# A change to a kernel

A Trainium2 kernel in Tile. Each change is traced through the code before it is run; then its result is given, and at the end why.

## The inputs

From the reference program:

~~~python
kernel_name = 'mk_conv_attn_hybrid_d2_conv_nchw256_99c4c0'
~~~

The reference program's inputs, by name, type and shape:

~~~text
x: float32 [2, 256, 48, 48]
L0_conv_Wq: float32 [256, 256]
L0_conv_bq: float32 [256]
L0_conv_Wk: float32 [256, 256]
L0_conv_bk: float32 [256]
L0_conv_Wv: float32 [256, 256]
L0_conv_bv: float32 [256]
L0_conv_Wp: float32 [64, 2]
L0_conv_bp: float32 [64]
L0_conv_Wfc: float32 [2304, 256]
L0_conv_w1: float32 [256, 1, 3, 3]
L0_conv_w2: float32 [256, 1, 3, 3]
L0_conv_rate1: float32 []
L0_conv_rate2: float32 []
L1_attn_W_in: float32 [1160, 256]
L1_attn_conv_w: float32 [640, 4]
L1_attn_conv_b: float32 [640]
L1_attn_dt_bias: float32 [8]
L1_attn_A_log: float32 [8]
L1_attn_Dp: float32 [8]
L1_attn_gnorm_w: float32 [512]
L1_attn_norm_w: float32 [256]
L1_attn_W_out: float32 [256, 512]
L1_ffn_Wg: float32 [256, 8]
L1_ffn_bg: float32 [8]
L1_ffn_W1: float32 [8, 256, 1024]
L1_ffn_b1: float32 [8, 1024]
L1_ffn_W2: float32 [8, 1024, 256]
L1_ffn_b2: float32 [8, 256]
~~~

## The kernel

This version passes the check below. Parts that the changes do not touch are left out, as marked.

~~~python
from contextlib import ExitStack
import numpy as np
import concourse.bass as bass
import concourse.tile as tile
from concourse import mybir
from concourse._compat import with_exitstack
F32 = mybir.dt.float32
AF = mybir.ActivationFunctionType
ALU = mybir.AluOpType
AX = mybir.AxisListType
P = 128
B, C, H, W = 2, 256, 48, 48
N = H * W
NH = C // P
HD = 64
PAD = 3
HP = H + 2 * PAD
QR, QC = 8, 16
KR, KC = QR + 2 * PAD, QC + 2 * PAD
NKEY = KR * KC
KCH = ((0, 5), (5, 5), (10, 4))
NRB, NCB = H // QR, W // QC
NATT = 3
NEG = -3.0e38
DI, DS, SH = 512, 64, 8
CONV = DI + 2 * DS
NM = CONV // P
DPROJ = 2 * DI + 2 * DS + SH
NJ = 3
TB = NJ * P
NBLK = N // TB
E, HID = 8, 1024
NHC = HID // P
F32_EPS = float(np.finfo(np.float32).eps)
_VEC = {}
_n = 0
for _name, _k in (
    ("bq", NH), ("bk", NH), ("bp", 1), ("w1", NH * 9), ("w2", NH * 9), ("norm_w", NH),
    ("gnorm_w", DI // P), ("conv_w", NM * 4), ("conv_b", NM), ("b1", E * NHC),
):
    _VEC[_name] = (_n, _n + _k)
    _n += _k
NVEC = _n
_ROW = {}
_n = 0
for _name, _k in (
    ("bv", C), ("dt_bias", SH), ("A_log", SH), ("Dp", SH), ("bg", E), ("rate1", 1), ("rate2", 1),
):
    _ROW[_name] = (_n, _n + _k)
    _n += _k
NROW = _n
_CST = {}
_n = 0
for _name, _k in (
    ("ident", P), ("le", P), ("gt", P), ("group", P), ("amask", NKEY), ("rank", E),
):
    _CST[_name] = (_n, _n + _k)
    _n += _k
NCST = _n
def bcast(ap, axis, shape):
    return ap.unsqueeze(axis).to_broadcast(shape)
def together(*streams):
    streams = list(streams)
    while streams:
        for s in list(streams):
            if next(s, StopIteration) is StopIteration:
                streams.remove(s)
        yield
def interleave(*streams):
    for _ in together(*streams):
        pass
class Kernel:
    def __init__(self, ctx, tc, ins, out):
        self.ctx, self.tc, self.nc = ctx, tc, tc.nc
        self.ins, self.out = ins, out
    def pool(self, name, bufs, ctx=None, **kw):
        return (ctx or self.ctx).enter_context(self.tc.tile_pool(name=name, bufs=bufs, **kw))
    def bank(self):
        return self.ps.tile([P, 512], F32, tag="bank", name="bank")
    def banks(self):
        return self.ps2.tile([P, 2, 512], F32, tag="banks", name="banks")
    def setup(self):
        nc, ins = self.nc, self.ins
        self.ps = self.pool("ps", 4, space=bass.MemoryType.PSUM)
        self.ps2 = self.pool("ps2", 2, space=bass.MemoryType.PSUM)
        self.const = const = self.pool("const", 1)
        self.small = self.pool("small", 4)
        cst = const.tile([P, NCST], F32, name="cst")
        nc.sync.dma_start(cst, ins["cst"])
        vec = const.tile([P, NVEC], F32, name="vec")
        nc.sync.dma_start(vec, ins["vec"])
        row = const.tile([P, NROW], F32, name="row")
        nc.sync.dma_start(row, ins["row"].to_broadcast([P, NROW]))
        self.c = {k: cst[:, a:b] for k, (a, b) in _CST.items()}
        self.v = {k: vec[:, a:b] for k, (a, b) in _VEC.items()}
        self.r = {k: row[:, a:b] for k, (a, b) in _ROW.items()}
        self.ident = self.c["ident"]
        self.half = const.tile([P, 8], F32, name="half")
        nc.vector.memset(self.half, -0.5)
        self.ones = const.tile([P, DS], F32, name="ones")
        nc.vector.memset(self.ones, 1.0)
    def rsqrt(self, out, in_, eps, scale=1.0):
        nc = self.nc
        k = in_.shape[-1]
        t = self.small.tile([P, k], F32, tag=f"rs{k}", name="rs")
        nc.vector.tensor_scalar(t, in_, scale, eps, ALU.mult, ALU.add)
        nc.gpsimd.tensor_tensor(out, t, self.half[:, :k], ALU.pow)
    def layer0(self, ctx):
        nc, ins, v, r = self.nc, self.ins, self.v, self.r
        wts = self.pool("l0w", 1, ctx)
        self.xpp = self.pool("xpp", 1, ctx)
        self.att = self.pool("att", NATT, ctx)
        w = {}
        for k in ("Wq", "Wk", "Wv"):
            w[k] = wts.tile([P, NH, C], F32, name=k)
            nc.scalar.dma_start(w[k], ins[k].rearrange("(h p) o -> p h o", p=P))
        wp = wts.tile([2, P], F32, name="wp")
        nc.scalar.dma_start(wp, ins["Wp"])
        pos = self.xpp.tile([2, HP, HP], F32, tag="kp0", name="pos")
        nc.scalar.dma_start(pos, ins["pos"].rearrange("a (r c) -> a r c", r=HP))
        bq8 = wts.tile([P, NH], F32, name="bq8")
        nc.vector.tensor_scalar(bq8, v["bq"], HD ** -0.5, None, ALU.mult)
        bkp = wts.tile([P, NH], F32, name="bkp")
        nc.vector.tensor_scalar(bkp, v["bk"], v["bp"], None, ALU.add)
        w2r = wts.tile([P, NH * 9], F32, name="w2r")
        nc.vector.tensor_scalar(w2r, v["w2"], r["rate2"], None, ALU.mult)
        pe = wts.tile([P, HP, HP], F32, name="pe")
        for g in range(6):
            ps = self.bank()
            nc.tensor.matmul(ps[:, : 9 * HP], lhsT=wp, rhs=pos[:, 9 * g : 9 * g + 9, :], start=True, stop=True)
            nc.scalar.copy(pe[:, 9 * g : 9 * g + 9, :], ps[:, : 9 * HP].rearrange("p (r c) -> p r c", r=9))
        self.l0 = dict(w, bq8=bq8, bkp=bkp, w2r=w2r, pe=pe)
        for b in range(B):
            self.layer0_image(b)
            if b == 0:
                self.scale_weights()
    def group_norm(self, b, h):
        nc = self.nc
        x = self.x[b][:, h, :]
        st = self.small.tile([P, 6, 6], F32, tag="gst", name="gst")
        for i in range(6):
            nc.vector.bn_stats(st[:, i, :], x[:, i * 384 : (i + 1) * 384])
        mv = self.small.tile([P, 2], F32, tag="gmv", name="gmv")
        nc.vector.bn_aggr(mv, st)
        ps = self.bank()
        nc.tensor.matmul(ps[:, 0:1], lhsT=self.c["group"], rhs=mv[:, 0:1], start=True, stop=True)
        mean = self.small.tile([P, 1], F32, tag="gmean", name="gmean")
        nc.vector.tensor_copy(mean, ps[:, 0:1])
        d = self.small.tile([P, 1], F32, tag="gd", name="gd")
        nc.vector.tensor_sub(d, mv[:, 0:1], mean)
        vd = self.small.tile([P, 1], F32, tag="gvd", name="gvd")
        nc.vector.scalar_tensor_tensor(vd, d, d, mv[:, 1:2], ALU.mult, ALU.add)
        ps = self.bank()
        nc.tensor.matmul(ps[:, 0:1], lhsT=self.c["group"], rhs=vd, start=True, stop=True)
        rstd = self.small.tile([P, 1], F32, tag="grstd", name="grstd")
        self.rsqrt(rstd, ps[:, 0:1], 1e-5)
        xp = self.xpp.tile([P, HP, HP], F32, tag=f"xp{h}", name=f"xp{h}")
# ... lines 158 to 170 left out
    def conv_steps(self, b, xp):
        nc = self.nc
        def taps(o, i, w, off, first):
            for k in sorted(range(9), key=lambda k: k != 4):
                di, dj = k // 3 - 1, k % 3 - 1
                r0, r1 = max(0, -di), min(H, H - di)
                c0, c1 = max(0, -dj), min(W, W - dj)
                src = i[:, off + r0 + di : off + r1 + di, off + c0 + dj : off + c1 + dj]
                dst = o[:, r0:r1, c0:c1]
                if first and k == 4:
                    nc.vector.tensor_scalar(dst, src, w[:, k : k + 1], None, ALU.mult)
                else:
                    nc.vector.scalar_tensor_tensor(dst, src, w[:, k : k + 1], dst, ALU.mult, ALU.add)
                if k not in (0, 4):
                    yield
        for h in range(NH):
            cols = slice(9 * h, 9 * h + 9)
            hid = self.att.tile([P, H, W], F32, tag="hid", name="hid", bufs=1)
            yield from taps(hid, xp[h], self.v["w1"][:, cols], PAD, True)
# ... lines 190 to 192 left out
    def layer0_image(self, b):
        nc, l0 = self.nc, self.l0
        xp = [self.group_norm(b, h) for h in range(NH)]
        q, kp = [], []
        for h in range(NH):
            qh = self.xpp.tile([P, NRB, NCB, QR * QC], F32, tag=f"q{h}", name=f"q{h}")
# ... lines 199 to 213 left out
            kh = self.xpp.tile([P, HP, HP], F32, tag=f"kp{h}", name=f"kp{h}")
# ... lines 215 to 227 left out
        def blocks(first):
            for i in range(first, NRB * NCB, NATT):
                yield from self.attend(b, i // NCB, i % NCB, xp, q, kp)
        interleave(*[blocks(i) for i in range(NATT)], self.conv_steps(b, xp))
    def attend(self, b, rb, cb, xp, q, kp):
        nc, l0, att = self.nc, self.l0, self.att
        r0, c0 = rb * QR, cb * QC
        win = att.tile([P, NH, NKEY], F32, tag="win", name="win")
# ... lines 236 to 239 left out
        val = att.tile([P, len(KCH), C], F32, tag="val", name="val")
# ... lines 241 to 249 left out
        prob = att.tile([P, 4, NKEY], F32, tag="prob", name="prob")
        top = self.small.tile([P, 4], F32, tag="top", name="top")
# ... lines 252 to 265 left out
        ntop = self.small.tile([P, 4], F32, tag="ntop", name="ntop")
        nc.vector.tensor_scalar(ntop, top, -1.0, None, ALU.mult)
        den = self.small.tile([P, 4], F32, tag="den", name="den")
# ... lines 269 to 272 left out
        rden = self.small.tile([P, 4], F32, tag="rden", name="rden")
# ... lines 274 to 278 left out
        for h in range(NH):
            pt = att.tile([P, 2, len(KCH), P], F32, tag="pt", name="pt")
# ... lines 281 to 287 left out
            nc.scalar.copy(
                pt[:full, :, :2, :].rearrange("p j i q -> p j (i q)"), ps[:full, :, : 2 * P],
            )
            nc.scalar.copy(pt[:last, :, 2, :], ps[:last, :, 2 * P : 3 * P])
            yield
            po = self.bank()
            for j in range(2):
                a = 2 * h + j
                for i, (kr, nr) in enumerate(KCH):
                    nk = nr * KC
                    nc.tensor.matmul(
                        po[j * HD : (j + 1) * HD, :P], lhsT=val[:nk, i, a * HD : (a + 1) * HD], rhs=pt[:nk, j, i, :],
                        start=i == 0, stop=i == len(KCH) - 1,
                    )
            x = self.x[b][:, h, :].rearrange("p (r c) -> p r c", r=H)[:, r0 : r0 + QR, c0 : c0 + QC]
            nc.vector.tensor_tensor(x, po[:, :P].rearrange("p (r c) -> p r c", r=QR), x, ALU.add)
    def mamba(self, ctx):
        self.m = self.pool("m", 2, ctx)
        self.state, self.halo = {}, {}
        interleave(*[self.mamba_image(b) for b in range(B)])
    def mamba_weights(self):
        nc, ins, r = self.nc, self.ins, self.r
        wts = self.pool("l1w", 1)
        win = wts.tile([P, NH, DPROJ], F32, name="win")
        nc.sync.dma_start(win, ins["W_in"].rearrange("(h p) o -> p h o", p=P))
        wout = wts.tile([P, DI // P, C], F32, name="wout")
        nc.sync.dma_start(wout, ins["W_out"].rearrange("(h p) o -> p h o", p=P))
        wg = wts.tile([P, NH, E], F32, name="wg")
        nc.sync.dma_start(wg, ins["Wg"].rearrange("(h p) o -> p h o", p=P))
        b2 = wts.tile([E, C], F32, name="b2")
        nc.sync.dma_start(b2, ins["b2"])
        na = wts.tile([P, SH], F32, name="na")
        nc.scalar.activation(na, r["A_log"], AF.Exp)
        nc.vector.tensor_scalar(na, na, -1.0, None, ALU.mult)
        self.l1 = dict(win=win, wout=wout, wg=wg, b2=b2, na=na)
    def scale_weights(self):
        nc, l1, v = self.nc, self.l1, self.v
        for name, norm, n in (("win", "norm_w", NH), ("wout", "gnorm_w", DI // P)):
            for k in range(n):
                w = l1[name][:, k, :]
                nc.gpsimd.tensor_scalar(w, w, v[norm][:, k : k + 1], None, ALU.mult)
    def transposes(self, out, pieces, engine=None):
        nc = self.nc
        ps = self.bank()
        n = 0
        for piece in pieces:
            k = piece.shape[0]
            nc.tensor.transpose(ps[: piece.shape[-1], n : n + k], piece, self.ident[:k, :k])
            n += k
        (engine or nc.scalar.copy)(out, ps[:, :n])
    def halves(self, ap):
        return ap.rearrange("p (k q) -> p k q", k=NH)
    def residual(self, g, j):
        b, blk = divmod(g, NBLK)
        return self.x[b][:, :, blk * TB + j * P : blk * TB + (j + 1) * P]
    def layer_norm(self, t, eps):
        nc, small, nj = self.nc, self.small, len(t)
        st = small.tile([P, nj, 6], F32, tag=f"lst{nj}", name="lst")
        mv = small.tile([P, nj, 2], F32, tag=f"lmv{nj}", name="lmv")
        for j in range(nj):
            nc.vector.bn_stats(st[:, j, :], t[j])
            nc.vector.bn_aggr(mv[:, j, :], st[:, j, :])
        rstd = small.tile([P, nj], F32, tag=f"lrs{nj}", name="lrs")
        self.rsqrt(rstd, mv[:, :, 1], eps)
        return mv, rstd
    def project(self, ps, lhs, rhs):
        for k in range(NH):
            self.nc.tensor.matmul(ps, lhsT=lhs(k), rhs=rhs(k), start=k == 0, stop=k == NH - 1)
    def mamba_image(self, b):
        tail = iter(())
        for blk in range(NBLK):
            block = {}
            yield from together(self.mamba_front(b, blk, block), tail)
            tail = iter(())
            for j in range(NJ):
                yield from together(self.scan_chunk(b, blk, j, block), tail)
                tail = self.mamba_tail(b * NBLK + blk, j, block)
        yield from tail
    def mamba_front(self, b, blk, block):
        nc, l1, small = self.nc, self.l1, self.small
        t0 = blk * TB
        win = l1["win"]
        t = self.m.tile([P, NJ, C], F32, tag="al", name="t")
# ... lines 371 to 374 left out
        ms = small.tile([P, NJ], F32, tag="ms", name="ms")
        nc.vector.tensor_mul(ms, rs, rs)
        nc.vector.tensor_mul(ms, ms, mv[:, :, 1])
        rr = small.tile([P, NJ], F32, tag="rr", name="rr")
        self.rsqrt(rr, ms, F32_EPS)
        u = self.m.tile([P, NJ, C], F32, tag="mt", name="u")
# ... lines 381 to 391 left out
        xn = self.m.tile([P, NH, TB], F32, tag="xn", name="xn")
# ... lines 393 to 395 left out
        raw = self.m.tile([P, NM, TB + 3], F32, tag="raw", name="raw")
# ... lines 397 to 404 left out
        self.halo[b] = small.tile([P, NM, 3], F32, tag=f"halo{b}", name="halo", bufs=2)
        nc.vector.tensor_copy(self.halo[b], raw[:, :, TB : TB + 3])
        yield
        xc = self.m.tile([P, NM, TB], F32, tag="xc", name="xc")
# ... lines 409 to 419 left out
        ct = self.m.tile([DS, TB], F32, tag="ct", name="ct")
        nc.sync.dma_start(ct, xc[DS:P, NM - 1, :])
        z = self.m.tile([P, NJ, DI], F32, tag="z", name="z")
# ... lines 423 to 429 left out
        dt = small.tile([P, NJ, SH], F32, tag="dt", name="dt")
        nc.vector.tensor_tensor(
            dt, pd[:, : NJ * SH].rearrange("p (j s) -> p j s", j=NJ), bcast(self.r["dt_bias"], 1, [P, NJ, SH]), ALU.add
        )
        self.softplus(dt)
        a = small.tile([P, NJ, SH], F32, tag="a", name="a")
        nc.vector.tensor_tensor(a, dt, bcast(l1["na"], 1, [P, NJ, SH]), ALU.mult)
        lg = small.tile([P, NJ, E], F32, tag="lg", name="lg")
        block.update(xc=xc, bt=bt, ct=ct, z=z, dt=dt, a=a, lg=lg)
    def mamba_tail(self, g, j, block):
        nc, l1, small, lg, y = self.nc, self.l1, self.small, block["lg"], block["y", j]
        sq = self.m.tile([P, DI], F32, tag="yi", name="sq")
        ss = small.tile([P, 1], F32, tag="ss", name="ss")
        nc.scalar.activation(sq, y, AF.Square, accum_out=ss)
        rg = small.tile([P, 1], F32, tag="rg", name="rg")
        self.rsqrt(rg, ss, 1e-5, 1.0 / DI)
        yield
        yt = self.m.tile([P, DI // P, P], F32, tag="yt", name="yt")
        self.transposes(
            yt.rearrange("p k q -> p (k q)"), [y[:, k * P : (k + 1) * P] for k in range(DI // P)]
        )
        yield
        ps = self.bank()
        for k in range(DI // P):
            nc.tensor.matmul(
                ps[:, :C], lhsT=yt[:, k, :], rhs=l1["wout"][:, k, :], start=k == 0, stop=k == DI // P - 1
            )
        hj = self.residual(g, j)
        nc.vector.scalar_tensor_tensor(hj, self.halves(ps[:, :C]), rg, hj, ALU.mult, ALU.add)
        mv2, rs2 = self.layer_norm([hj], 1e-5)
        u2 = self.m.tile([P, C], F32, tag="yt", name="u2")
        nc.vector.tensor_scalar(self.halves(u2), hj, mv2[:, 0, 0:1], rs2, ALU.subtract, ALU.mult)
        yield
        u2t = self.u2t[g][:, :, j * P : (j + 1) * P]
        ps = self.bank()
        for k in range(NH):
            nc.tensor.transpose(ps[:, k * P : (k + 1) * P], u2[:, k * P : (k + 1) * P], self.ident)
        nc.scalar.copy(u2t, ps[:, :C].rearrange("p (k q) -> p k q", k=NH))
        yield
        ps = self.bank()
        self.project(ps[:, :E], lambda k: u2t[:, k, :], lambda k: l1["wg"][:, k, :])
        nc.vector.tensor_tensor(lg[:, j, :], ps[:, :E], self.r["bg"], ALU.add)
        if j == NJ - 1:
            self.gate(g, lg)
    def softplus(self, x):
        nc, small = self.nc, self.small
        e, w, c = (small.tile([P, NJ, SH], F32, tag=f"sp{k}", name=f"sp{k}") for k in range(3))
        nc.vector.tensor_scalar(e, x, -1.0, None, ALU.mult)
        nc.vector.tensor_tensor(e, e, x, ALU.min)
        nc.scalar.activation(e, e, AF.Exp)
        nc.vector.tensor_scalar(w, e, 1.0, None, ALU.add)
        nc.vector.tensor_scalar(c, w, -1.0, None, ALU.add)
        nc.vector.tensor_sub(c, e, c)
        nc.vector.reciprocal(e, w)
        nc.vector.tensor_mul(c, c, e)
        nc.scalar.activation(w, w, AF.Ln)
        nc.vector.tensor_add(w, w, c)
        nc.vector.scalar_tensor_tensor(x, x, 0.0, w, ALU.max, ALU.add)
    def scan_chunk(self, b, blk, j, block):
        xc, bt, ct, dt, a = (block[k] for k in ("xc", "bt", "ct", "dt", "a"))
        first = blk == 0 and j == 0
        nc, small, le, gt = self.nc, self.small, self.c["le"], self.c["gt"]
        cols = slice(j * P, (j + 1) * P)
        aj, dtj = a[:, j, :], dt[:, j, :]
        hp = lambda ap: ap.rearrange("p (s q) -> p s q", s=SH)
        al = self.m.tile([P, SH, P], F32, tag="al", name="al")
        nc.gpsimd.tensor_tensor(al, bcast(le, 1, [P, SH, P]), bcast(aj, 2, [P, SH, P]), ALU.mult)
        pg = self.bank()
        nc.tensor.matmul(pg[:, 0:P], lhsT=bt[:, cols], rhs=ct[:, cols], start=True, stop=True)
        nc.tensor.matmul(pg[:, P : P + SH], lhsT=le, rhs=aj, start=True, stop=True)
        nc.tensor.matmul(pg[:, P + SH : P + 2 * SH], lhsT=gt, rhs=aj, start=True, stop=True)
        nc.tensor.matmul(pg[:DS, P + 2 * SH : P + 3 * SH], lhsT=self.ones, rhs=aj, start=True, stop=True)
        nc.tensor.transpose(pg[:, 256 : 256 + DS], bt[:, cols], self.ident[:DS, :DS])
        gm = self.m.tile([P, P], F32, tag="gm", name="gm")
        nc.vector.tensor_tensor(gm, pg[:, 0:P], le, ALU.mult)
        ex = small.tile([P, 2 * SH], F32, tag="ex", name="ex")
        nc.scalar.activation(ex, pg[:, P : P + 2 * SH], AF.Exp)
        et = small.tile([DS, SH], F32, tag="et", name="et")
        nc.scalar.activation(et, pg[:DS, P + 2 * SH : P + 3 * SH], AF.Exp)
        btt = self.m.tile([P, DS], F32, tag="btt", name="btt")
        nc.scalar.copy(btt, pg[:, 256 : 256 + DS])
        xt = self.m.tile([P, DI], F32, tag="xt", name="xt")
        self.transposes(xt, [xc[:, k, cols] for k in range(DI // P)])
        xd = self.m.tile([P, DI], F32, tag="xd", name="xd")
        nc.vector.tensor_tensor(hp(xd), hp(xt), bcast(dtj, 2, [P, SH, HD]), ALU.mult)
        xw = self.m.tile([P, DI], F32, tag="xw", name="xw")
        nc.gpsimd.tensor_tensor(hp(xw), hp(xd), bcast(ex[:, SH:], 2, [P, SH, HD]), ALU.mult)
        yield
        pd = self.banks()
        for k in range(2):
            nc.tensor.matmul(
                pd[:, k, :], lhsT=gt, rhs=al[:, 4 * k : 4 * k + 4, :].rearrange("p s t -> p (s t)"),
                start=True, stop=True,
            )
        mt = self.m.tile([P, SH, P], F32, tag="mt", name="mt")
        nc.scalar.activation(mt.rearrange("p s t -> p (s t)"), pd.rearrange("p k t -> p (k t)"), AF.Exp)
        nc.vector.tensor_tensor(mt, mt, bcast(gm, 1, [P, SH, P]), ALU.mult)
        y = self.m.tile([P, DI], F32, tag="y", name="y", bufs=4)
        nc.gpsimd.tensor_tensor(hp(y), hp(xt), bcast(self.r["Dp"], 2, [P, SH, HD]), ALU.mult)
        yield
        old = self.state.get(b)
        if not first:
            ps = self.bank()
            nc.tensor.matmul(ps, lhsT=ct[:, cols], rhs=old, start=True, stop=True)
            yi = self.m.tile([P, DI], F32, tag="yi", name="yi")
            nc.vector.tensor_tensor(hp(yi), hp(ps), bcast(ex[:, :SH], 2, [P, SH, HD]), ALU.mult)
            nc.gpsimd.tensor_add(y, y, yi)
        pst = self.bank()
        nc.tensor.matmul(pst[:DS, :], lhsT=btt, rhs=xw, start=True, stop=True)
        state = self.state[b] = small.tile([DS, DI], F32, tag=f"state{b}", name="state", bufs=2)
        if first:
            nc.vector.tensor_copy(state, pst[:DS, :])
        else:
            nc.vector.tensor_tensor(hp(state), hp(old), bcast(et, 2, [DS, SH, HD]), ALU.mult)
            nc.vector.tensor_add(state, pst[:DS, :], state)
        yield
        py = self.bank()
        for s in range(SH):
            nc.tensor.matmul(
                py[:, s * HD : (s + 1) * HD], lhsT=mt[:, s, :], rhs=xd[:, s * HD : (s + 1) * HD], start=True, stop=True
            )
        nc.vector.tensor_add(y, py, y)
        nc.gpsimd.tensor_mul(y, y, block["z"][:, j, :])
        block["y", j] = y
    def gate(self, g, lg):
        nc, small = self.nc, self.small
        shape = [P, NJ, E]
        rank = bcast(self.c["rank"], 1, shape)
        def first_max(name, x):
            top = small.tile([P, NJ], F32, tag=f"top{name}", name="top")
            nc.vector.tensor_reduce(top, x, AX.X, ALU.max)
            oh = small.tile(shape, F32, tag=f"oh{name}", name="oh")
            nc.vector.tensor_tensor(oh, x, bcast(top, 2, shape), ALU.is_equal)
            nc.vector.tensor_tensor(oh, oh, rank, ALU.mult)
            pick = small.tile([P, NJ], F32, tag=f"pick{name}", name="pick")
            nc.vector.tensor_reduce(pick, oh, AX.X, ALU.max)
            nc.vector.tensor_tensor(oh, rank, bcast(pick, 2, shape), ALU.is_equal)
            return top, oh
        top1, oh1 = first_max("1", lg)
        rest = small.tile(shape, F32, tag="rest", name="rest")
        nc.vector.scalar_tensor_tensor(rest, oh1, NEG, lg, ALU.mult, ALU.add)
        top2, oh2 = first_max("2", rest)
        e = small.tile([P, NJ], F32, tag="ge", name="ge")
        nc.vector.tensor_sub(e, top2, top1)
        nc.scalar.activation(e, e, AF.Exp)
        s = small.tile([P, NJ], F32, tag="gs", name="gs")
        nc.vector.tensor_scalar(s, e, 1.0, None, ALU.add)
        nc.vector.reciprocal(s, s)
        w = self.w[g]
        nc.vector.tensor_tensor(oh2, oh2, bcast(e, 2, shape), ALU.mult)
        nc.vector.tensor_add(w, oh1, oh2)
        nc.vector.tensor_tensor(w, w, bcast(s, 2, shape), ALU.mult)
        for j in range(NJ):
            ps = self.bank()
            nc.tensor.transpose(ps[:E, 0:P], w[:, j, :], self.ident)
            wt = small.tile([E, P], F32, tag="wt", name="wt")
            nc.scalar.copy(wt, ps[:E, 0:P])
            ps = self.bank()
            nc.tensor.matmul(ps[:, :C], lhsT=wt, rhs=self.l1["b2"], start=True, stop=True)
            hj = self.residual(g, j)
            nc.vector.tensor_add(hj, self.halves(ps[:, :C]), hj)
    def experts(self, ctx):
        nc, ins = self.nc, self.ins
        wp = self.pool("ew", 2, ctx)
        hp = self.pool("eh", 2, ctx)
        for e in range(E):
            w1 = wp.tile([P, NH, HID], F32, tag="w1", name="w1")
            nc.sync.dma_start(w1, ins["W1"][e].rearrange("(k p) o -> p k o", p=P))
            w2 = wp.tile([P, NHC, C], F32, tag="w2", name="w2")
            nc.scalar.dma_start(w2, ins["W2"][e].rearrange("(k p) o -> p k o", p=P))
            for g in range(B * NBLK):
                hid = hp.tile([P, NHC, TB], F32, tag="hid", name="hid")
                for c in range(NHC):
                    ps = self.bank()
                    for k in range(NH):
                        nc.tensor.matmul(
                            ps[:, :TB], lhsT=w1[:, k, c * P : (c + 1) * P], rhs=self.u2t[g][:, k, :],
                            start=k == 0, stop=k == NH - 1,
                        )
                    nc.scalar.activation(
                        hid[:, c, :], ps[:, :TB], AF.Gelu, bias=self.v["b1"][:, e * NHC + c : e * NHC + c + 1]
                    )
                for j in range(NJ):
                    po = self.ps2.tile([P, 2, 512], F32, tag="banks", name="po")[:, 0, :C]
                    for c in range(NHC):
                        nc.tensor.matmul(
                            po, lhsT=hid[:, c, j * P : (j + 1) * P], rhs=w2[:, c, :], start=c == 0, stop=c == NHC - 1
                        )
                    hj = self.residual(g, j)
                    nc.vector.scalar_tensor_tensor(hj, self.halves(po), self.w[g][:, j, e : e + 1], hj, ALU.mult, ALU.add)
                if e == E - 1:
                    self.store(hp, g)
    def store(self, pool, g):
        b, blk = divmod(g, NBLK)
        for k in range(NH):
            o = pool.tile([P, TB], F32, tag="o", name="o")
            self.transposes(o, [self.residual(g, j)[:, k, :] for j in range(NJ)], self.nc.vector.tensor_copy)
            self.nc.sync.dma_start(self.out[b, k * P : (k + 1) * P, blk * TB : (blk + 1) * TB], o)
    def run(self):
        nc = self.nc
        self.setup()
        xpool = self.pool("x", 1)
        self.x = [xpool.tile([P, NH, N], F32, name=f"x{b}") for b in range(B)]
        for b in range(B):
            for h in range(NH):
                nc.sync.dma_start(self.x[b][:, h, :], self.ins["x"][b, h * P : (h + 1) * P, :])
        self.mamba_weights()
        with ExitStack() as l0:
            self.layer0(l0)
        up = self.pool("u2t", 1)
        self.u2t = [up.tile([P, NH, TB], F32, name=f"u2t{g}") for g in range(B * NBLK)]
        self.w = [up.tile([P, NJ, E], F32, name=f"w{g}") for g in range(B * NBLK)]
        with ExitStack() as l1:
            self.mamba(l1)
        with ExitStack() as ffn:
            self.experts(ffn)
@with_exitstack
def tile_kernel(ctx, tc, ins, out):
    Kernel(ctx, tc, ins, out).run()
def _constants():
    i = np.arange(P)
    le = (i[:, None] <= i[None, :]).astype(np.float32)
    group = np.where(i[:, None] // 8 == i[None, :] // 8, np.float32(1 / 8), np.float32(0)).astype(np.float32)
    q, key = np.arange(QR * QC), np.arange(NKEY)
    dr = key[None, :] // KC - q[:, None] // QC
    dc = key[None, :] % KC - q[:, None] % QC
    near = (dr >= 0) & (dr <= 2 * PAD) & (dc >= 0) & (dc <= 2 * PAD)
    amask = np.where(near, np.float32(0), np.float32(NEG))
    rank = np.tile(np.arange(E, 0, -1, dtype=np.float32), (P, 1))
    parts = {"ident": np.eye(P, dtype=np.float32), "le": le, "gt": np.ascontiguousarray(1 - le), "group": group,
             "amask": amask, "rank": rank}
    cst = np.concatenate([parts[k] for k in _CST], axis=1).astype(np.float32)
    lin = np.linspace(-1.0, 1.0, W, dtype=np.float32)
    loc = np.stack([np.tile(lin[None, :], (H, 1)), np.tile(lin[:, None], (1, W))])
    pos = np.pad(loc, ((0, 0), (PAD, PAD), (PAD, PAD)), mode="reflect").reshape(2, HP * HP)
    return {"cst": cst, "pos": np.ascontiguousarray(pos)}
def _arrays(i):
    i = {k: np.asarray(a) for k, a in i.items()}
    l0 = lambda k: i["L0_conv_" + k]
    at = lambda k: i["L1_attn_" + k]
    ff = lambda k: i["L1_ffn_" + k]
    cols = lambda a: a.reshape(-1, P).T
    taps = lambda a, k: a.reshape(-1, P, k).transpose(1, 0, 2).reshape(P, -1)
    vec = {
        "bq": cols(l0("bq")), "bk": cols(l0("bk")), "bp": cols(np.tile(l0("bp"), 2)),
        "w1": taps(l0("w1"), 9), "w2": taps(l0("w2"), 9), "norm_w": cols(at("norm_w")),
        "gnorm_w": cols(at("gnorm_w")), "conv_w": taps(at("conv_w"), 4), "conv_b": cols(at("conv_b")),
        "b1": cols(ff("b1")),
    }
    row = {
        "bv": l0("bv"), "dt_bias": at("dt_bias"), "A_log": at("A_log"), "Dp": at("Dp"), "bg": ff("bg"),
        "rate1": l0("rate1").reshape(1), "rate2": l0("rate2").reshape(1),
    }
    out = {
        "x": i["x"].reshape(B, C, N),
        "Wq": l0("Wq").T, "Wk": l0("Wk").T, "Wv": l0("Wv").T,
        "Wp": np.tile(l0("Wp").T, (1, 2)),
        "W_in": at("W_in").T, "W_out": at("W_out").T,
        "Wg": ff("Wg"), "W1": ff("W1"), "W2": ff("W2"), "b2": ff("b2"),
        "vec": np.concatenate([vec[k] for k in _VEC], axis=1),
        "row": np.concatenate([row[k] for k in _ROW])[None, :],
        **_constants(),
    }
    return {k: np.ascontiguousarray(a) for k, a in out.items()}
def kernel(**inputs):
    import concourse.bacc as bacc
    from concourse.bass_utils import run_bass_kernel_spmd
    arrays = _arrays(inputs)
    nc = bacc.Bacc("TRN2", target_bir_lowering=False, num_devices=1)
    ins = {
        k: nc.dram_tensor(f"in_{k}", a.shape, mybir.dt.from_np(a.dtype), kind="ExternalInput").ap()
        for k, a in arrays.items()
    }
    out = nc.dram_tensor("out", (B, C, N), F32, kind="ExternalOutput").ap()
    with tile.TileContext(nc) as tc:
        tile_kernel(tc, ins, out)
    r = run_bass_kernel_spmd(nc, [{f"in_{k}": a for k, a in arrays.items()}], core_ids=[0])
    return r.results[0]["out"].reshape(B, C, H, W)
~~~

## The check

Each version is built for the chip and then run in the instruction-level simulator with its race detector on. The run must end, and the outputs must be finite and agree with the reference within bounds. A version can fail by a data race, a semaphore race, a deadlock, NaN or inf, wrong values, a read of memory that it has not written, or a refusal by the build. The simulator fills memory that was never written with NaN and refuses most reads of bytes that still belong to an earlier tile. Tile gives a tile its slot at its first write; tiles of one tag take their slots in the order in which the code first writes them, while other ready work may be reordered; a deadlock over slots is found when the kernel is built.

## Change 1, to the kernel above

~~~diff
--- before.py
+++ after.py
@@ -5,6 +5,7 @@
 from concourse import mybir
 from concourse._compat import with_exitstack
 F32 = mybir.dt.float32
+I32 = mybir.dt.int32
 AF = mybir.ActivationFunctionType
 ALU = mybir.AluOpType
 AX = mybir.AxisListType
@@ -31,12 +32,17 @@
 NBLK = N // TB
 E, HID = 8, 1024
 NHC = HID // P
+TR = 256
+CAP = B * N
+NT = 2 * B * N // TR + E - 1
+NROWS = E * CAP + (E - 1) * TR
+WCOL = NH * HID + NHC * C + NHC + C
 F32_EPS = float(np.finfo(np.float32).eps)
 _VEC = {}
 _n = 0
 for _name, _k in (
     ("bq", NH), ("bk", NH), ("bp", 1), ("w1", NH * 9), ("w2", NH * 9), ("norm_w", NH),
-    ("gnorm_w", DI // P), ("conv_w", NM * 4), ("conv_b", NM), ("b1", E * NHC),
+    ("gnorm_w", DI // P), ("conv_w", NM * 4), ("conv_b", NM),
 ):
     _VEC[_name] = (_n, _n + _k)
     _n += _k
@@ -53,6 +59,7 @@
 _n = 0
 for _name, _k in (
     ("ident", P), ("le", P), ("gt", P), ("group", P), ("amask", NKEY), ("rank", E),
+    ("base", E), ("thr", CAP // TR), ("tri", E * E), ("tid", NT),
 ):
     _CST[_name] = (_n, _n + _k)
     _n += _k
@@ -97,7 +104,7 @@
         self.ident = self.c["ident"]
         self.half = const.tile([P, 8], F32, name="half")
         nc.vector.memset(self.half, -0.5)
-        self.ones = const.tile([P, DS], F32, name="ones")
+        self.ones = const.tile([P, P], F32, name="ones")
         nc.vector.memset(self.ones, 1.0)
     def rsqrt(self, out, in_, eps, scale=1.0):
         nc = self.nc
@@ -314,12 +321,10 @@
         nc.sync.dma_start(wout, ins["W_out"].rearrange("(h p) o -> p h o", p=P))
         wg = wts.tile([P, NH, E], F32, name="wg")
         nc.sync.dma_start(wg, ins["Wg"].rearrange("(h p) o -> p h o", p=P))
-        b2 = wts.tile([E, C], F32, name="b2")
-        nc.sync.dma_start(b2, ins["b2"])
         na = wts.tile([P, SH], F32, name="na")
         nc.scalar.activation(na, r["A_log"], AF.Exp)
         nc.vector.tensor_scalar(na, na, -1.0, None, ALU.mult)
-        self.l1 = dict(win=win, wout=wout, wg=wg, b2=b2, na=na)
+        self.l1 = dict(win=win, wout=wout, wg=wg, na=na)
     def scale_weights(self):
         nc, l1, v = self.nc, self.l1, self.v
         for name, norm, n in (("win", "norm_w", NH), ("wout", "gnorm_w", DI // P)):
@@ -457,10 +462,11 @@
         hj = self.residual(g, j)
         nc.vector.scalar_tensor_tensor(hj, self.halves(ps[:, :C]), rg, hj, ALU.mult, ALU.add)
         mv2, rs2 = self.layer_norm([hj], 1e-5)
-        u2 = self.m.tile([P, C], F32, tag="yt", name="u2")
+        u2 = self.m.tile([P, C], F32, tag="u2", name="u2", bufs=2 * NJ + 2)
+        block["u2", j] = u2
         nc.vector.tensor_scalar(self.halves(u2), hj, mv2[:, 0, 0:1], rs2, ALU.subtract, ALU.mult)
         yield
-        u2t = self.u2t[g][:, :, j * P : (j + 1) * P]
+        u2t = self.m.tile([P, NH, P], F32, tag="u2t", name="u2t")
         ps = self.bank()
         for k in range(NH):
             nc.tensor.transpose(ps[:, k * P : (k + 1) * P], u2[:, k * P : (k + 1) * P], self.ident)
@@ -470,7 +476,7 @@
         self.project(ps[:, :E], lambda k: u2t[:, k, :], lambda k: l1["wg"][:, k, :])
         nc.vector.tensor_tensor(lg[:, j, :], ps[:, :E], self.r["bg"], ALU.add)
         if j == NJ - 1:
-            self.gate(g, lg)
+            self.gate(g, lg, [block["u2", i] for i in range(NJ)])
     def softplus(self, x):
         nc, small = self.nc, self.small
         e, w, c = (small.tile([P, NJ, SH], F32, tag=f"sp{k}", name=f"sp{k}") for k in range(3))
@@ -498,7 +504,7 @@
         nc.tensor.matmul(pg[:, 0:P], lhsT=bt[:, cols], rhs=ct[:, cols], start=True, stop=True)
         nc.tensor.matmul(pg[:, P : P + SH], lhsT=le, rhs=aj, start=True, stop=True)
         nc.tensor.matmul(pg[:, P + SH : P + 2 * SH], lhsT=gt, rhs=aj, start=True, stop=True)
-        nc.tensor.matmul(pg[:DS, P + 2 * SH : P + 3 * SH], lhsT=self.ones, rhs=aj, start=True, stop=True)
+        nc.tensor.matmul(pg[:DS, P + 2 * SH : P + 3 * SH], lhsT=self.ones[:, :DS], rhs=aj, start=True, stop=True)
         nc.tensor.transpose(pg[:, 256 : 256 + DS], bt[:, cols], self.ident[:DS, :DS])
         gm = self.m.tile([P, P], F32, tag="gm", name="gm")
         nc.vector.tensor_tensor(gm, pg[:, 0:P], le, ALU.mult)
@@ -551,7 +557,7 @@
         nc.vector.tensor_add(y, py, y)
         nc.gpsimd.tensor_mul(y, y, block["z"][:, j, :])
         block["y", j] = y
-    def gate(self, g, lg):
+    def gate(self, g, lg, u2):
         nc, small = self.nc, self.small
         shape = [P, NJ, E]
         rank = bcast(self.c["rank"], 1, shape)
@@ -569,61 +575,132 @@
         rest = small.tile(shape, F32, tag="rest", name="rest")
         nc.vector.scalar_tensor_tensor(rest, oh1, NEG, lg, ALU.mult, ALU.add)
         top2, oh2 = first_max("2", rest)
-        e = small.tile([P, NJ], F32, tag="ge", name="ge")
-        nc.vector.tensor_sub(e, top2, top1)
-        nc.scalar.activation(e, e, AF.Exp)
-        s = small.tile([P, NJ], F32, tag="gs", name="gs")
-        nc.vector.tensor_scalar(s, e, 1.0, None, ALU.add)
-        nc.vector.reciprocal(s, s)
         w = self.w[g]
-        nc.vector.tensor_tensor(oh2, oh2, bcast(e, 2, shape), ALU.mult)
-        nc.vector.tensor_add(w, oh1, oh2)
-        nc.vector.tensor_tensor(w, w, bcast(s, 2, shape), ALU.mult)
+        nc.vector.tensor_sub(w[:, :, 1], top2, top1)
+        nc.scalar.activation(w[:, :, 1], w[:, :, 1], AF.Exp)
+        nc.vector.tensor_scalar(w[:, :, 0], w[:, :, 1], 1.0, None, ALU.add)
+        nc.vector.reciprocal(w[:, :, 0], w[:, :, 0])
+        nc.vector.tensor_mul(w[:, :, 1], w[:, :, 1], w[:, :, 0])
+        cnt = small.tile(shape, F32, tag="cnt", name="cnt")
+        nc.vector.tensor_add(cnt, oh1, oh2)
+        ps = self.bank()
+        flat = cnt.rearrange("p j e -> p (j e)")
+        nc.tensor.matmul(ps[:, 0 : NJ * E], lhsT=self.c["le"], rhs=flat, start=True, stop=True)
+        nc.tensor.matmul(ps[:, NJ * E : 2 * NJ * E], lhsT=self.ones, rhs=flat, start=True, stop=True)
+        place = small.tile(shape, F32, tag="place", name="place")
         for j in range(NJ):
-            ps = self.bank()
-            nc.tensor.transpose(ps[:E, 0:P], w[:, j, :], self.ident)
-            wt = small.tile([E, P], F32, tag="wt", name="wt")
-            nc.scalar.copy(wt, ps[:E, 0:P])
-            ps = self.bank()
-            nc.tensor.matmul(ps[:, :C], lhsT=wt, rhs=self.l1["b2"], start=True, stop=True)
-            hj = self.residual(g, j)
-            nc.vector.tensor_add(hj, self.halves(ps[:, :C]), hj)
+            nc.vector.tensor_add(place[:, j, :], ps[:, j * E : (j + 1) * E], self.taken)
+            nc.vector.tensor_add(self.taken, ps[:, (NJ + j) * E : (NJ + j + 1) * E], self.taken)
+        rowf = small.tile([P, NJ, 2], F32, tag="rowf", name="rowf")
+        for k, oh in enumerate((oh1, oh2)):
+            nc.vector.tensor_tensor(oh, oh, place, ALU.mult)
+            nc.vector.tensor_reduce(rowf[:, :, k], oh, AX.X, ALU.add)
+        rows = self.rows[g]
+        nc.vector.tensor_copy(rows, rowf)
+        for j in range(NJ):
+            for k in range(2):
+                nc.gpsimd.indirect_dma_start(
+                    self.xs, bass.IndirectOffsetOnAxis(ap=rows[:, j, k : k + 1], axis=0), u2[j], None
+                )
+    def plan(self):
+        nc, small = self.nc, self.small
+        n, k, tri, tid = P, CAP // TR, self.c["tri"], self.c["tid"]
+        rows = small.tile([n, E], F32, tag="prows", name="prows", bufs=1)
+        nc.vector.tensor_sub(rows, self.taken, self.c["base"])
+        full = small.tile([n, E, k], F32, tag="pfull", name="pfull", bufs=1)
+        nc.vector.tensor_tensor(full, bcast(rows, 2, [n, E, k]), bcast(self.c["thr"], 1, [n, E, k]), ALU.is_gt)
+        tiles = small.tile([n, E], F32, tag="ptiles", name="ptiles", bufs=1)
+        nc.vector.tensor_reduce(tiles, full, AX.X, ALU.add)
+        sums = small.tile([n, E, E], F32, tag="psums", name="psums", bufs=1)
+        nc.vector.tensor_tensor(sums, bcast(tiles, 1, [n, E, E]), tri.rearrange("p (a b) -> p a b", a=E), ALU.mult)
+        end = small.tile([n, E], F32, tag="pend", name="pend", bufs=1)
+        nc.vector.tensor_reduce(end, sums, AX.X, ALU.add)
+        shape = [n, NT, E]
+        done = small.tile(shape, F32, tag="pdone", name="pdone", bufs=1)
+        nc.vector.tensor_tensor(done, bcast(tid, 2, shape), bcast(end, 1, shape), ALU.is_ge)
+        which = small.tile([n, NT], F32, tag="pwhich", name="pwhich", bufs=1)
+        nc.vector.tensor_reduce(which, done, AX.X, ALU.add)
+        nc.vector.tensor_tensor(done, done, bcast(end, 1, shape), ALU.mult)
+        begin = small.tile([n, NT], F32, tag="pbegin", name="pbegin", bufs=1)
+        nc.vector.tensor_reduce(begin, done, AX.X, ALU.max)
+        nc.vector.tensor_sub(begin, tid, begin)
+        nc.vector.tensor_scalar(begin, begin, float(TR), None, ALU.mult)
+        nc.vector.scalar_tensor_tensor(begin, which, float(CAP), begin, ALU.mult, ALU.add)
+        nc.vector.tensor_scalar(which, which, float(E - 1), float(P), ALU.min, ALU.mult)
+        where = small.tile([n, 2, NT], I32, tag="pwhere", name="pwhere", bufs=1)
+        nc.vector.tensor_copy(where[:, 0, :], begin)
+        nc.vector.tensor_copy(where[:, 1, :], which)
+        return where
+    def value(self, ap, engines, most):
+        loads, v = self.nc.values_load_multi_w_load_instructions(
+            ap, engines, min_val=0, max_val=most, bass_reorder=False,
+            skip_runtime_bounds_check_because="plan() computes it from counts that sum to 2 B N",
+        )
+        for i in loads:
+            self.tc.keep_in_program_order(i)
+        return v[0]
     def experts(self, ctx):
         nc, ins = self.nc, self.ins
         wp = self.pool("ew", 2, ctx)
         hp = self.pool("eh", 2, ctx)
-        for e in range(E):
-            w1 = wp.tile([P, NH, HID], F32, tag="w1", name="w1")
-            nc.sync.dma_start(w1, ins["W1"][e].rearrange("(k p) o -> p k o", p=P))
-            w2 = wp.tile([P, NHC, C], F32, tag="w2", name="w2")
-            nc.scalar.dma_start(w2, ins["W2"][e].rearrange("(k p) o -> p k o", p=P))
-            for g in range(B * NBLK):
-                hid = hp.tile([P, NHC, TB], F32, tag="hid", name="hid")
+        where = self.plan()
+        sp = [mybir.EngineType.SP]
+        def fetch(i):
+            row = self.value(where[0:1, 0, i : i + 1], sp, NROWS - TR)
+            part = self.value(where[0:1, 1, i : i + 1], sp, (E - 1) * P)
+            x = hp.tile([P, TR // P, C], F32, tag="ex", name="ex")
+            nc.sync.dma_start(x, self.xs[bass.ds(row, TR), :].rearrange("(j p) c -> p j c", p=P))
+            wt = wp.tile([P, WCOL], F32, tag="wt", name="wt")
+            self.tc.keep_in_program_order(nc.sync.dma_start(wt, ins["We"][bass.ds(part, P), :]))
+            return row, x, wt
+        fetched = [fetch(i) for i in range(2)]
+        for i in range(NT):
+            row, x, wt = fetched[i]
+            w1 = wt[:, : NH * HID].rearrange("p (k o) -> p k o", k=NH)
+            w2 = wt[:, NH * HID : NH * HID + NHC * C].rearrange("p (k o) -> p k o", k=NHC)
+            b1, b2 = wt[:, WCOL - C - NHC : WCOL - C], wt[:, WCOL - C :]
+            xt = hp.tile([P, NH, TR], F32, tag="ext", name="ext")
+            self.transposes(
+                xt.rearrange("p k q -> p (k q)"),
+                [x[:, j, k * P : (k + 1) * P] for k in range(NH) for j in range(TR // P)], nc.vector.tensor_copy,
+            )
+            hid = hp.tile([P, NHC, TR], F32, tag="hid", name="hid")
+            for c in range(NHC):
+                ps = self.bank()
+                for k in range(NH):
+                    nc.tensor.matmul(
+                        ps[:, :TR], lhsT=w1[:, k, c * P : (c + 1) * P], rhs=xt[:, k, :],
+                        start=k == 0, stop=k == NH - 1,
+                    )
+                nc.scalar.activation(hid[:, c, :], ps[:, :TR], AF.Gelu, bias=b1[:, c : c + 1])
+            y = hp.tile([P, TR // P, C], F32, tag="ey", name="ey")
+            for j in range(TR // P):
+                po = self.ps2.tile([P, 2, 512], F32, tag="banks", name="po")[:, 0, :C]
                 for c in range(NHC):
-                    ps = self.bank()
-                    for k in range(NH):
-                        nc.tensor.matmul(
-                            ps[:, :TB], lhsT=w1[:, k, c * P : (c + 1) * P], rhs=self.u2t[g][:, k, :],
-                            start=k == 0, stop=k == NH - 1,
-                        )
-                    nc.scalar.activation(
-                        hid[:, c, :], ps[:, :TB], AF.Gelu, bias=self.v["b1"][:, e * NHC + c : e * NHC + c + 1]
-                    )
-                for j in range(NJ):
-                    po = self.ps2.tile([P, 2, 512], F32, tag="banks", name="po")[:, 0, :C]
-                    for c in range(NHC):
-                        nc.tensor.matmul(
-                            po, lhsT=hid[:, c, j * P : (j + 1) * P], rhs=w2[:, c, :], start=c == 0, stop=c == NHC - 1
-                        )
-                    hj = self.residual(g, j)
-                    nc.vector.scalar_tensor_tensor(hj, self.halves(po), self.w[g][:, j, e : e + 1], hj, ALU.mult, ALU.add)
-                if e == E - 1:
-                    self.store(hp, g)
+                    nc.tensor.matmul(
+                        po, lhsT=hid[:, c, j * P : (j + 1) * P], rhs=w2[:, c, :], start=c == 0, stop=c == NHC - 1
+                    )
+                nc.vector.tensor_add(y[:, j, :], po, b2)
+            nc.sync.dma_start(self.ys[bass.ds(row, TR), :].rearrange("(j p) c -> p j c", p=P), y)
+            if i + 2 < NT:
+                fetched.append(fetch(i + 2))
+        for g in range(B * NBLK):
+            for j in range(NJ):
+                hj = self.residual(g, j)
+                for k in range(2):
+                    yk = hp.tile([P, C], F32, tag="yk", name="yk", bufs=8)
+                    nc.gpsimd.indirect_dma_start(
+                        yk, None, self.ys, bass.IndirectOffsetOnAxis(ap=self.rows[g][:, j, k : k + 1], axis=0)
+                    )
+                    nc.vector.scalar_tensor_tensor(
+                        hj, self.halves(yk), self.w[g][:, j, k : k + 1], hj, ALU.mult, ALU.add
+                    )
+            self.store(hp, g)
     def store(self, pool, g):
         b, blk = divmod(g, NBLK)
         for k in range(NH):
-            o = pool.tile([P, TB], F32, tag="o", name="o")
-            self.transposes(o, [self.residual(g, j)[:, k, :] for j in range(NJ)], self.nc.vector.tensor_copy)
+            o = pool.tile([P, TB], F32, tag="o", name="o", bufs=4)
+            self.transposes(o, [self.residual(g, j)[:, k, :] for j in range(NJ)])
             self.nc.sync.dma_start(self.out[b, k * P : (k + 1) * P, blk * TB : (blk + 1) * TB], o)
     def run(self):
         nc = self.nc
@@ -636,9 +713,13 @@
         self.mamba_weights()
         with ExitStack() as l0:
             self.layer0(l0)
-        up = self.pool("u2t", 1)
-        self.u2t = [up.tile([P, NH, TB], F32, name=f"u2t{g}") for g in range(B * NBLK)]
-        self.w = [up.tile([P, NJ, E], F32, name=f"w{g}") for g in range(B * NBLK)]
+        up = self.pool("route", 1)
+        self.w = [up.tile([P, NJ, 2], F32, name=f"w{g}") for g in range(B * NBLK)]
+        self.rows = [up.tile([P, NJ, 2], I32, name=f"rows{g}") for g in range(B * NBLK)]
+        self.taken = up.tile([P, E], F32, name="taken")
+        nc.vector.tensor_copy(self.taken, self.c["base"])
+        self.xs = nc.dram_tensor("xs", (NROWS, C), F32).ap()
+        self.ys = nc.dram_tensor("ys", (NROWS, C), F32).ap()
         with ExitStack() as l1:
             self.mamba(l1)
         with ExitStack() as ffn:
@@ -657,7 +738,11 @@
     amask = np.where(near, np.float32(0), np.float32(NEG))
     rank = np.tile(np.arange(E, 0, -1, dtype=np.float32), (P, 1))
     parts = {"ident": np.eye(P, dtype=np.float32), "le": le, "gt": np.ascontiguousarray(1 - le), "group": group,
-             "amask": amask, "rank": rank}
+             "amask": amask, "rank": rank,
+             "base": np.tile(np.arange(E, dtype=np.float32) * CAP - 1, (P, 1)),
+             "thr": np.tile(np.arange(CAP // TR, dtype=np.float32) * TR, (P, 1)),
+             "tri": np.tile(np.tril(np.ones((E, E), np.float32)).reshape(1, -1), (P, 1)),
+             "tid": np.tile(np.arange(NT, dtype=np.float32), (P, 1))}
     cst = np.concatenate([parts[k] for k in _CST], axis=1).astype(np.float32)
     lin = np.linspace(-1.0, 1.0, W, dtype=np.float32)
     loc = np.stack([np.tile(lin[None, :], (H, 1)), np.tile(lin[:, None], (1, W))])
@@ -674,8 +759,11 @@
         "bq": cols(l0("bq")), "bk": cols(l0("bk")), "bp": cols(np.tile(l0("bp"), 2)),
         "w1": taps(l0("w1"), 9), "w2": taps(l0("w2"), 9), "norm_w": cols(at("norm_w")),
         "gnorm_w": cols(at("gnorm_w")), "conv_w": taps(at("conv_w"), 4), "conv_b": cols(at("conv_b")),
-        "b1": cols(ff("b1")),
     }
+    rows = lambda a: a.reshape(E, -1, P, a.shape[-1]).transpose(0, 2, 1, 3).reshape(E, P, -1)
+    experts = np.concatenate(
+        [rows(ff("W1")), rows(ff("W2")), ff("b1").reshape(E, NHC, P).transpose(0, 2, 1),
+         np.broadcast_to(ff("b2")[:, None, :], (E, P, C))], axis=2)
     row = {
         "bv": l0("bv"), "dt_bias": at("dt_bias"), "A_log": at("A_log"), "Dp": at("Dp"), "bg": ff("bg"),
         "rate1": l0("rate1").reshape(1), "rate2": l0("rate2").reshape(1),
@@ -685,7 +773,7 @@
         "Wq": l0("Wq").T, "Wk": l0("Wk").T, "Wv": l0("Wv").T,
         "Wp": np.tile(l0("Wp").T, (1, 2)),
         "W_in": at("W_in").T, "W_out": at("W_out").T,
-        "Wg": ff("Wg"), "W1": ff("W1"), "W2": ff("W2"), "b2": ff("b2"),
+        "Wg": ff("Wg"), "We": experts.reshape(E * P, WCOL),
         "vec": np.concatenate([vec[k] for k in _VEC], axis=1),
         "row": np.concatenate([row[k] for k in _ROW])[None, :],
         **_constants(),
~~~

### Trace

1. Hunks in order.
 - Constants: `TR = 256`, `CAP = 4608`, `NT = 43`, `NROWS = 36864 + 1792 = 38656`, `WCOL = 4360`. `b1` leaves `vec`, and `base`, `thr`, `tri`, `tid` join `cst`.
 - `ones` widens to [P, P]; the scan uses `self.ones[:, :DS]`.
 - `b2` leaves `mamba_weights`.
 - `mamba_tail`: `u2` gets its own tag with 8 slots, `u2t` becomes a per-chunk tile, and `gate` receives three `u2` tiles.
 - `gate`: weights become [P, NJ, 2]; running counts live in `self.taken`; indirect DMAs scatter `u2` rows into DRAM `xs`.
 - `plan` and `value`: the tile table, and its reads into SP registers.
 - `experts`: 43 tiles of 256 rows, loads from `xs` and `We`, stores to `ys`, then a gather.
 - `store`: `o` has 4 slots and ScalarE evacuates PSUM.
 - `run`: `w`, `rows`, `taken`, `xs`, `ys`. Host side: new constants and the packed `We`.

2. Does `u2` run out of slots? `bufs=2 * NJ + 2` is 8. Each image keeps chunks j = 0, 1, 2 until its gate scatters them, so two images hold at most 6. The dictionary also matches: the tail of j = 2 runs beside the next front, but `self.mamba_tail(b * NBLK + blk, j, block)` bound the old `block`, so `block["u2", i] for i in range(NJ)` finds three tiles of the right block. `yt` now carries one tile per tail over two slots. No cycle appears.

3. Are the destination rows right? `taken` starts at `e * 4608 - 1`. The matmul with `lhsT=self.c["le"]` gives an inclusive count over the partitions, since `le[k, m]` is 1 for k <= m. The first token of expert 0 gets -1 + 1 = 0, the second gets 1. `ones` gives the column totals on all 128 partitions, and `taken` grows by them after each j. For j = 1 the slice `ps[:, 8:16]` adds to the updated `taken`; the totals for j = 2 sit at `ps[:, 40:48]`. The largest value, about 36863, is an exact fp32 integer. `oh1` and `oh2` are multiplied by `place` only after `cnt` has used them. Rows are unique, which the Trainium skill's DMA page requires of a scatter.

4. Two matmuls with `start=True` write one bank, at columns 0:24 and 24:48. Could the second erase the first? The PSUM page says that `first_mm` clears bits and not data, and each group is one matmul on disjoint columns. Both results survive.

5. Gate weights: `w[:, :, 1]` becomes exp(top2 - top1), `w[:, :, 0]` becomes 1 / (1 + e), and then `w[:, :, 1]` becomes e / (1 + e). Those are the former factors. The bias `b2` moves into each expert row, and the two weights sum to one share each, so the sum agrees.

6. `plan` by hand. `rows = taken - base` is the count. With a count of 1100, `thr` values 0, 256, 512, 768, 1024 are below it: 5 tiles, covering 1280 rows. `tri` is lower triangular, so `end` is an inclusive sum. Tile `tid` gets `which` = number of ends <= tid, and `begin` = (tid - largest such end) * 256 + which * 4608. For tid 0 with a nonempty expert 0 this is row 0. For a tile past the total, `which` is 8 and the row is 36864 or more; the total is at least 36, so tid 42 gives at most 36864 + 6 * 256 = 38400 = `NROWS - TR`. In bounds. The weight index is clamped to 7 * 128 = `(E - 1) * P`. Also in bounds.

7. Weight layout: `rows(ff("W1"))` gives [E, P, 2 * 1024], W2 gives [E, P, 8 * 256], then 8 columns of b1 and 256 of b2. The slices take 0:2048, 2048:4096, `WCOL - C - NHC` = 4096 to 4104, and 4104:4360. They agree. Two `wt` slots take 34,880 bytes against 32,768 for the old pair, while the old twelve `u2t` tiles (36,864 bytes) are gone, so space does not grow.

8. Loop slots: `fetched` holds tiles 0 and 1; after tile i the code fetches i + 2, so `ex` and `wt` with two slots reuse the slot of tile i, whose readers come earlier. The store to `ys` uses `row` of tile i before `fetch(i + 2)` is written. Four transposes fill exactly 512 columns, ordered k then j, which is the layout of `xt`. VectorE reads PSUM and writes SBUF; that is legal.

9. Who writes the bytes that `nc.sync.dma_start(x, self.xs[bass.ds(row, TR), :]...)` reads? The only writer of `xs` is the scatter in `gate`. It writes 2 * 4608 = 9216 rows, one per routed token. The loads read 43 * 256 = 11008 rows. The difference is at least 1792 rows, whatever the routing.

10. Which rows are these? In step 6's example, rows 1100 to 1279 of that expert's region. In addition every tile past the last end reads a region from 36864 upward, where no token is ever placed. If all eight counts rounded up as far as possible the padding would sit inside tiles; if none did, seven whole tiles would be unwritten. No `memset` or DMA initialises `xs`, which is `nc.dram_tensor("xs", (NROWS, C), F32)`, an internal tensor without input data. So a read of unwritten memory occurs on every schedule.

11. Does the padding stay harmless? The check states that never-written memory holds NaN. A padding row enters `x`, then `nc.tensor.transpose`, which the tensor-engine page describes as a MATMUL with the identity, `out = in.T @ identity`. Read as plain arithmetic, a NaN times 0 spreads to the other tokens of that channel; if the mode only moves data, the NaN stays in its own columns. Either way it reaches `xt`, the W1 matmul, Gelu and `y`. The final gather takes only real rows, so in the second case the output could stay finite. The unwritten read itself does not go away.

12. DRAM ordering: `xs` and `ys` are raw DRAM tensors, not tiles of a DRAM pool, and their writers and readers sit on different queues (GpSimd scatter, SP load; SP store, GpSimd gather). The DMA page says that only the completion semaphore orders such accesses. Whether Tile tracks these handles does not show in the printed lines, so it stays a secondary doubt.

13. Weighing: the fault of steps 9 and 10 is arithmetic and independent of schedule, with 11008 rows read and 9216 written. The forecast is a refusal or failure at the load of `xs` from rows never written, the NaN of step 11 being the same event seen later. The DRAM ordering of step 12 ranks behind. A pass would need the simulator to tolerate the padding and the transpose to keep it in its own columns.

Verdict before the run: it reads memory that it has not written, or goes out of bounds (chance of passing: 24 in 100).

### Result

The version produced NaN or inf.

~~~text
NonfiniteError: xs has 30208 nan elements, 46.09375%
~~~

## Trying a fix

Steps 9 and 10 found it: 30208 of the 65536 elements in one 256 by 256 load from `xs` are 118 rows never scattered, 46.09375%. Zeroing all `NROWS` rows before any scatter covers every routing; `ys` needs nothing, since its gather takes only stored rows.

~~~diff
--- before.py
+++ after.py
@@ -720,4 +720,11 @@
         nc.vector.tensor_copy(self.taken, self.c["base"])
         self.xs = nc.dram_tensor("xs", (NROWS, C), F32).ap()
+        zero = up.tile([P, C], F32, name="zero")
+        nc.vector.memset(zero, 0.0)
+        for a in range(0, NROWS, CAP):
+            n = min(CAP, NROWS - a)
+            nc.sync.dma_start(
+                self.xs[a : a + n, :].rearrange("(n p) c -> p n c", p=P), bcast(zero, 1, [P, n // P, C])
+            )
         self.ys = nc.dram_tensor("ys", (NROWS, C), F32).ap()
         with ExitStack() as l1:
~~~

Eight DMAs of 4608 rows and one of 1792 cover all 38656 rows, so padding loads finite zeros and the experts turn it into finite, unused rows. The tile adds 1024 bytes per partition, less than the removed `u2t` tiles. The main risk is order: the scatters must wait for the zeros through dependencies on raw DRAM `xs`. A later fault in the register-addressed stores or the gather may also have been hidden, but a pass is likelier. Chance of passing: 77 in 100.

The patched version passed the check.

The run confirms that zeroing all `NROWS` rows of `xs` gives the padding loads finite data, and that `ys` needs no zeros. The patch cures the fault and keeps the whole change. It costs one `zero` tile and nine extra stores, whose rows include those that scatters overwrite later. The patched version was not run on a chip. The pass does not show what orders accesses to the raw tables on different queues.

## Why change 1 failed

The rule is the check's own: a row that is loaded needs an earlier writer, even if its result is dropped. Before the change the experts read `self.u2t[g]` in whole blocks, which `mamba_tail` had filled for every token, so there were no padding rows and no DRAM table.

On a chip the padding would hold leftover HBM contents. Harm then depends on whether a PE transpose spreads a NaN bit pattern to its neighbours.

The trace in hindsight. The forecast had the right cause. Its verdict named an unwritten read or an access out of bounds; the run reported the unwritten read as NaN, and step 6 had already found the tile loads in bounds. Steps 9 and 10 decided it, and they hold. The failure at the load that step 13 forecast fits the message, which names `xs` and whose count and percentage give 65536 elements, the size of one load. Step 11's doubt about the transpose stays open. Step 12's doubt, raw DRAM tables between queues, also stands in the patched version, which adds the zero stores as earlier writers of `xs`; the race detector reported no race in that run.

To carry over. When a change gathers a variable number of rows into fixed-size tiles through a DRAM scratch table, compare the rows loaded with the rows written. Every padding row that is loaded needs a writer ordered before its load, even if its result is dropped; a row that is never loaded needs none.
